# Down projection: high and low halves of the half-empty last inner chunk packed into one matmul for two of the seven operands

A Trainium2 kernel in raw Bass, reviewed for correctness before it was run.

## The reference

~~~python
import numpy as np
import jax
import jax.numpy as jnp
def _softmax(x, axis=-1):
    return jax.nn.softmax(x, axis=axis)
def _gelu(x):
    return jax.nn.gelu(x, approximate=True)
def _silu(x):
    return jax.nn.silu(x)
def _sigmoid(x):
    return jax.nn.sigmoid(x)
def _layernorm(x, axis=-1, eps=1e-05):
    m = jnp.mean(x, axis=axis, keepdims=True)
    v = jnp.var(x, axis=axis, keepdims=True)
    return (x - m) / jnp.sqrt(v + eps)
def _scatter_add(tgt, idx, src, axis=0):
    return tgt.at[idx].add(src)
def _segment_sum(src, seg, n):
    return jax.ops.segment_sum(src, seg, n)
kernel_name = 'mk_adaln_ffn_d2_seqx_r4_d31ccf'
def setup_inputs(seed: int=0):
    np.random.seed(seed)
    _w = jnp.asarray
    def _rec_inputs():
        import jax
        import jax.numpy as jnp
        _rk = jax.random.key(seed)
        x = -7.109e-05 + 0.9999 * jax.random.normal(jax.random.fold_in(_rk, 1), (32, 64, 1024), jnp.float32)
        _lenS = 64 - jax.random.randint(jax.random.fold_in(_rk, 7), (32,), 0, max(1, 64 // 4) + 1, jnp.int32)
        _lenS2 = 64 - jax.random.randint(jax.random.fold_in(_rk, 8), (32,), 0, max(1, 64 // 4) + 1, jnp.int32)
        itok_B_0_15 = jax.random.randint(jax.random.fold_in(_rk, 11), (32,), 0, 16, jnp.int32)
        itok_B_3_7 = jax.random.randint(jax.random.fold_in(_rk, 12), (32,), 3, 8, jnp.int32)
        return (x, itok_B_0_15, itok_B_3_7)
    x, itok_B_0_15, itok_B_3_7 = _rec_inputs()
    def _L0_cond_setup():
        import jax, jax.numpy as jnp
        import numpy as np
        NUM_CONDITIONS = 16
        IN_CH = 64
        OUT_CH = 64
        B = 64
        T = 1024
        key = jax.random.key(seed)
        k_x, k_w, k_c = jax.random.split(key, 3)
        x = jax.random.normal(k_x, (B, IN_CH, T), dtype=jnp.float32)
        bound = float(np.sqrt(6.0 / IN_CH))
        weights = jax.random.uniform(k_w, (NUM_CONDITIONS, IN_CH, OUT_CH), dtype=jnp.float32, minval=-bound, maxval=bound)
        condition = jax.random.randint(k_c, (B,), 0, NUM_CONDITIONS, dtype=jnp.int64)
        return {'x': x, 'weights': weights, 'condition': condition}
    _L0_cond_all = _L0_cond_setup()
    _L0_cond_in = {k: v for k, v in _L0_cond_all.items() if k in ('weights',)}
    del _L0_cond_all
    def _L0_ffn_setup():
        import jax, jax.numpy as jnp
        import numpy as np
        B, S, IN, OUT = (4, 512, 1024, 1024)
        E, K, R = (8, 2, 16)
        CAP_FACTOR = 3.0
        ALPHA = 1.0 / R
        LN_EPS = 1e-05
        key = jax.random.key(seed)
        ks = jax.random.split(key, 6)
        return {'x': jax.random.normal(ks[0], (B, S, IN), dtype=jnp.float32), 'weight': jax.random.normal(ks[1], (OUT, IN), dtype=jnp.float32) * 0.02, 'lora_A': jax.random.normal(ks[2], (E, IN, R), dtype=jnp.float32) / np.sqrt(R), 'lora_B': jax.random.normal(ks[3], (E, R, OUT), dtype=jnp.float32) * 0.02, 'gw1': jax.random.normal(ks[4], (4 * E, IN), dtype=jnp.float32) * 0.02, 'gb1': jnp.zeros((4 * E,), dtype=jnp.float32), 'ln_gamma': jnp.ones((4 * E,), dtype=jnp.float32), 'ln_beta': jnp.zeros((4 * E,), dtype=jnp.float32), 'gw2': jax.random.normal(ks[5], (E, 4 * E), dtype=jnp.float32) * 0.02, 'gb2': jnp.zeros((E,), dtype=jnp.float32)}
    _L0_ffn_all = _L0_ffn_setup()
    _L0_ffn_in = {k: v for k, v in _L0_ffn_all.items() if k in ('weight', 'lora_A', 'lora_B', 'gw1', 'gb1', 'ln_gamma', 'ln_beta', 'gw2', 'gb2')}
    del _L0_ffn_all
    def _L1_cond_setup():
        import jax, jax.numpy as jnp
        import numpy as np
        MAX_LORAS, OUT, IN = (8, 1024, 1024)
        B, S = (4, 512)
        key = jax.random.key(seed)
        k1, k2, k3 = jax.random.split(key, 3)
        x = jax.random.normal(k1, (B, S, IN), dtype=jnp.float32)
        weight = jax.random.normal(k2, (MAX_LORAS, OUT, IN), dtype=jnp.float32) * 0.02
        adapter_ids = jax.random.randint(k3, (B,), 0, MAX_LORAS, dtype=jnp.int32)
        return {'x': x, 'weight': weight, 'adapter_ids': adapter_ids}
    _L1_cond_all = _L1_cond_setup()
    _L1_cond_in = {k: v for k, v in _L1_cond_all.items() if k in ('weight',)}
    del _L1_cond_all
    def _L1_ffn_setup():
        import jax, jax.numpy as jnp
        import numpy as np
        EPS = 1e-05
        def _bitlinear(x, w):
            scale = jnp.mean(jnp.abs(w))
            q = jnp.round(jnp.clip(w / (scale + EPS), -1.0, 1.0))
            deq = q * scale
            return x @ deq.T
        key = jax.random.key(seed)
        k1, k2, k3, k4 = jax.random.split(key, 4)
        B, S, H, I = (4, 512, 1024, 2752)
        return {'hidden_states': jax.random.normal(k1, (B, S, H), dtype=jnp.float32), 'w_gate': jax.random.normal(k2, (I, H), dtype=jnp.float32) * 0.02, 'w_up': jax.random.normal(k3, (I, H), dtype=jnp.float32) * 0.02, 'w_down': jax.random.normal(k4, (H, I), dtype=jnp.float32) * 0.02}
    _L1_ffn_all = _L1_ffn_setup()
    _L1_ffn_in = {k: v for k, v in _L1_ffn_all.items() if k in ('w_gate', 'w_up', 'w_down')}
    del _L1_ffn_all
    return {'x': x, 'itok_B_0_15': itok_B_0_15, 'itok_B_3_7': itok_B_3_7, 'L0_cond_weights': _L0_cond_in['weights'], 'L0_ffn_weight': _L0_ffn_in['weight'], 'L0_ffn_lora_A': _L0_ffn_in['lora_A'], 'L0_ffn_lora_B': _L0_ffn_in['lora_B'], 'L0_ffn_gw1': _L0_ffn_in['gw1'], 'L0_ffn_gb1': _L0_ffn_in['gb1'], 'L0_ffn_ln_gamma': _L0_ffn_in['ln_gamma'], 'L0_ffn_ln_beta': _L0_ffn_in['ln_beta'], 'L0_ffn_gw2': _L0_ffn_in['gw2'], 'L0_ffn_gb2': _L0_ffn_in['gb2'], 'L1_cond_weight': _L1_cond_in['weight'], 'L1_ffn_w_gate': _L1_ffn_in['w_gate'], 'L1_ffn_w_up': _L1_ffn_in['w_up'], 'L1_ffn_w_down': _L1_ffn_in['w_down']}
def reference(x, itok_B_0_15, itok_B_3_7, L0_cond_weights, L0_ffn_weight, L0_ffn_lora_A, L0_ffn_lora_B, L0_ffn_gw1, L0_ffn_gb1, L0_ffn_ln_gamma, L0_ffn_ln_beta, L0_ffn_gw2, L0_ffn_gb2, L1_cond_weight, L1_ffn_w_gate, L1_ffn_w_up, L1_ffn_w_down):
    import jax
    import jax.numpy as jnp
    def _L0_cond_ref(x, weights, condition):
        import jax, jax.numpy as jnp
        import numpy as np
        NUM_CONDITIONS = 16
        IN_CH = 64
        OUT_CH = 64
        B = 64
        T = 1024
        W = weights[condition]
        return jnp.einsum('bct,bcd->bdt', x, W)
    def _L0_ffn_ref(x, weight, lora_A, lora_B, gw1, gb1, ln_gamma, ln_beta, gw2, gb2):
        import jax, jax.numpy as jnp
        import numpy as np
        B, S, IN, OUT = (4, 512, 1024, 1024)
        E, K, R = (8, 2, 16)
        CAP_FACTOR = 3.0
        ALPHA = 1.0 / R
        LN_EPS = 1e-05
        orig_shape = x.shape
        xf = x.reshape(-1, orig_shape[-1])
        N = xf.shape[0]
        capacity = int(CAP_FACTOR * N / E)
        h = xf @ gw1.T + gb1
        mu = jnp.mean(h, axis=-1, keepdims=True)
        var = jnp.mean((h - mu) ** 2, axis=-1, keepdims=True)
        h = (h - mu) * jax.lax.rsqrt(var + LN_EPS) * ln_gamma + ln_beta
        h = jax.nn.relu(h)
        gates = h @ gw2.T + gb2
        top_v, top_i = jax.lax.top_k(gates, K)
        top_g = jax.nn.softmax(top_v, axis=-1)
        onehot = (top_i[..., None] == jnp.arange(E)).astype(xf.dtype)
        counts = onehot.sum(axis=0)
        allowed = (counts <= capacity).astype(xf.dtype)
        w = jnp.einsum('nke,nk,ke->ne', onehot, top_g, allowed)
        main = xf @ weight.T
        tmp = jnp.einsum('ni,eir->enr', xf, lora_A)
        tmp = tmp * w.T[:, :, None]
        lora = jnp.einsum('enr,ero->no', tmp, lora_B) * ALPHA
        out = main + lora
        return out.reshape(*orig_shape[:-1], weight.shape[0])
    def _L1_cond_ref(x, weight, adapter_ids):
        import jax, jax.numpy as jnp
        import numpy as np
        MAX_LORAS, OUT, IN = (8, 1024, 1024)
        B, S = (4, 512)
        w = weight[adapter_ids]
        return jnp.einsum('bsi,boi->bso', x, w)
    def _L1_ffn_ref(hidden_states, w_gate, w_up, w_down):
        import jax, jax.numpy as jnp
        import numpy as np
        EPS = 1e-05
        def _bitlinear(x, w):
            scale = jnp.mean(jnp.abs(w))
            q = jnp.round(jnp.clip(w / (scale + EPS), -1.0, 1.0))
            deq = q * scale
            return x @ deq.T
        gate = _bitlinear(hidden_states, w_gate)
        up = _bitlinear(hidden_states, w_up)
        inter = gate * up
        out = _bitlinear(inter, w_down)
        return out
    x = x + _L0_ffn_ref(_L0_cond_ref(x, L0_cond_weights, itok_B_0_15), L0_ffn_weight, L0_ffn_lora_A, L0_ffn_lora_B, L0_ffn_gw1, L0_ffn_gb1, L0_ffn_ln_gamma, L0_ffn_ln_beta, L0_ffn_gw2, L0_ffn_gb2)
    x = x + _L1_ffn_ref(_L1_cond_ref(x, L1_cond_weight, itok_B_3_7), L1_ffn_w_gate, L1_ffn_w_up, L1_ffn_w_down)
    return x
_drawn_inputs = setup_inputs
def setup_inputs(seed=0):
    import zlib
    import numpy as np
    out = dict(_drawn_inputs(seed))
    spreads = {'L0_ffn_gb1': (0.0, 0.8),
     'L0_ffn_ln_gamma': (1.0, 0.6),
     'L0_ffn_ln_beta': (0.0, 0.8),
     'L0_ffn_gb2': (0.0, 0.318)}
    factors = {'L0_ffn_lora_A': 3.082, 'L0_ffn_lora_B': 3.096, 'L0_ffn_gw1': 3.433, 'L0_ffn_gw2': 3.559}
    for name, (base, spread) in spreads.items():
        noise = np.random.default_rng([zlib.crc32(name.encode()), seed]).standard_normal(out[name].shape)
        drawn = base * np.exp(spread * noise) if base else spread * noise
        out[name] = jnp.asarray(drawn.astype(out[name].dtype))
    for name, factor in factors.items():
        out[name] = (out[name] * factor).astype(out[name].dtype)
    return out
~~~

## The kernel before

This version passed the check below.

Parts that the change does not touch are left out, as marked.

~~~python
from contextlib import ExitStack
import concourse.bass as bass
from concourse import mybir
F32 = mybir.dt.float32
F16 = mybir.dt.float16
I8 = mybir.dt.int8
I32 = mybir.dt.int32
U8 = mybir.dt.uint8
I16 = mybir.dt.int16
ALU = mybir.AluOpType
ACT = mybir.ActivationFunctionType
X = mybir.AxisListType.X
ds = bass.ds
P = 128
NB, SEQ, D = 32, 64, 1024
NTOK = NB * SEQ
NT = NTOK // P
KC = D // P
H = D // 2
E, R, GH = 8, 16, 32
ER = E * R
CAPACITY = 3 * NTOK // E
NADP = 8
NSLOT = (NB + NADP) // 2
INNER = 2752
IC = (INNER + P - 1) // P
LAST = INNER - (IC - 1) * P
GRP = 512
HALF = GRP // 2
NP = IC // 2
NG = NTOK // GRP
TPG = GRP // P
READ_DUMMY, WRITE_DUMMY, SECOND_DUMMY = NB, NB + 2, NB + 3
ACT_COLS = (NB + 4) * SEQ
ACT_SCALE = 2.0 ** 4
WGT_SCALE = 2.0 ** 10
PROD = ACT_SCALE * WGT_SCALE
INTER_SCALE = 2.0 ** 4
ROUND = 1.5 * 2.0 ** 23 + 15360.0
BITS = 15360.0
LN_EPS = 1e-5
Q_EPS = 1e-5
QT = NT // 4
PIECE_G = 1280
NPIECE_G = -(-INNER * D // P // PIECE_G)
NMIX = 8
MIX_PAIR = (1, 0, 1, 0, 1, 0, 1, 0, 1, 2, 0, 1, 2, 0, 1, 2)
NGATE = 4
W0_PAIR = (3, 2, 3, 2, 3, 2, 0, 3)
FACTORS_AT = 6
NPIECE = 24
NBUF = 6
PIECE = -(-INNER * D // P * 2 // NPIECE)
F_PERM, F_POS, F_READ, F_WRITE, F_SECOND, F_RANK, F_ADP, F_CUM, F_USED, F_NEXT, F_COND = \
    0, 32, 64, 84, 104, 124, 144, 152, 160, 161, 181
NFIELD = 213
GATE_STEPS = ((1, 0, 0, True), (3, 3, 2, True), (4, 4, 1, True), (5, 5, 3, True),
              (2, 1, 0, False), (6, 2, 2, False), (0, 6, 3, False))
STEPS = ((1, 0, 0, True), (3, 3, 2, True), (4, 4, 1, True), (5, 5, 3, True),
         (0, 1, 0, False), (6, 2, 2, False), (2, 6, 3, False))
def build_program(nc, x, adapter_id, cond_id, cond_w, w0, lora_a, lora_b, gw1, gb1, ln_g, ln_b, gw2, gb2,
                  w1, w_gate, w_up, w_down, out):
    ctx = ExitStack()
    with ctx:
        def sb(name, shape, dt):
            return ctx.enter_context(nc.sbuf_tensor(name, shape, dt))
        def sem(name):
            return ctx.enter_context(nc.semaphore(name))
        w1s_dram = nc.dram_tensor("w1s_scratch", [NADP, KC, P, 2 * D], F16, kind="Internal").ap()
        x1_dram = nc.dram_tensor("x1_scratch", [NTOK, D], F32, kind="Internal").ap()
        wa_dram = nc.dram_tensor("wa_scratch", [NP, P, 2, 7 * H], F16, kind="Internal").ap()
        wb_dram = nc.dram_tensor("wb_scratch", [7, P, NP, H], F16, kind="Internal").ap()
# ... lines 73 to 164 left out
        pair = [ctx.enter_context(nc.psum_tensor(f"pair{i}", [P, D], F32)) for i in range(4)]
# ... lines 166 to 248 left out
        st_ready = sem("st_ready")
        inter_high = sem("inter_high")
        inter_low = sem("inter_low")
        step_loaded = [sem(f"step_loaded{i}") for i in range(2)]
# ... lines 253 to 282 left out
        def wait_if(eng, sem, n):
            if not isinstance(n, int) or n > 0:
                eng.wait_ge(sem, n)
        def at(a, i):
            if isinstance(i, int):
                return a[:, i]
            names = "bcd"[:len(a.shape) - 2]
# ... lines 290 to 298 left out
        def load_q(eng, p, h, n, last=False):
            rows, cols = ((IC - 1) * P, LAST) if last else ((p + h * NP) * P, P)
            for kind, src in enumerate((w_gate, w_up)):
                if last:
                    eng.wait_ge(q_turned[0], n - 1)
                    eng.dma_start(wq_gate[h][(LAST, 0)[kind]:(P, LAST)[kind], :], src[rows:rows + LAST, :])\
                       .then_inc(wq_loaded[h], 16)
                    continue
                if not isinstance(p, int) or n >= 2:
                    eng.wait_ge(q_turned[kind], n - 1)
                eng.dma_start((wq_gate, wq_up)[kind][h], src[ds(rows, cols), :])\
                   .then_inc(wq_loaded[2 * kind + h], 16)
            if not isinstance(p, int) or n >= 2:
                eng.wait_ge(q_turned[2], n - 1)
            eng.dma_start(wq_down[h].rearrange("p (t i) -> p t i", t=KC)[:, :, 0:cols],
                          wd_view[:, :, ds((p + h * NP - 1) * P + P, cols)]).then_inc(wq_loaded[4 + h], 16)
        def store_wa(eng, p, h, n):
            eng.wait_ge(wa_ready, n + 1)
            eng.dma_start(wa_dram[ds(p, 1), :, h].rearrange("a p n -> (a p) n"),
                          wa[h][:, 1:8, :].rearrange("p a b -> p (a b)")).then_inc(wa_stored[h], 16)
        def store_wb(eng, p):
            eng.wait_ge(wb_ready, p + 1)
            eng.dma_start(wb_dram[:, :, ds(p, 1), :].rearrange("o p a d -> p o (a d)"), wd[:, 0:7, :])\
               .then_inc(wb_stored, 16)
        def bank(s, i):
            return pair[2 * s + i // 2][:, (i % 2) * H:(i % 2 + 1) * H]
        NPREP0 = KC
        INDEX_ALL = 8
        def gate_bank(t):
            return pair[(2, 2, 1)[t % 3]][:, (0, H, H)[t % 3]:(0, H, H)[t % 3] + ER + GH]
        def halves_at(a, p0, p1):
            return [a[:, :, ds(p * SEQ, SEQ)] for p in (p0, p1)]
        def piece_cols(p):
            return slice(p * PIECE_G, min((p + 1) * PIECE_G, INNER * D // P))
        FIRST_OPTIONAL = NSLOT - 3
        def piece_size(p):
            last = NPIECE // 2 - 1
            return PIECE if p % (last + 1) < last else INNER * D // P - last * PIECE
        def loads(t):
            return 16 * (t + 3)
        def stores(t):
            return 16 * t
        block = ctx.enter_context(nc.Block())
        @block.sync
        def _(sp):
            def load_w(rows, r, slot):
                if isinstance(r, int) and r < NPREP0:
                    wait_if(sp, w_transposed, r - 3)
                else:
                    sp.wait_ge(w_low, r - 3)
                sp.dma_start(w_nat[slot], rows).then_inc(w_loaded[slot], 16)
            def load_pair(dst, done, t):
                b0 = field(sp, F_PERM, 2 * t, NB - 1)
                b1 = field(sp, F_PERM, 2 * t + 1, NB - 1)
                sp.dma_start(dst[0:SEQ, :], x_rows[ds(b0 * SEQ, SEQ), :]).then_inc(done, 16)
                sp.dma_start(dst[SEQ:P, :], x_rows[ds(b1 * SEQ, SEQ), :]).then_inc(done, 16)
            def load_mix(t):
                wait_if(sp, y_done, t - NMIX + 1)
                sp.dma_start(mix_nat[t % NMIX], x_rows[t * P:(t + 1) * P, :]).then_inc(mix_loaded[t % NMIX], 16)
            def load_w0(r):
                load_w(w0[r * P:(r + 1) * P, :], r, r % 4)
# ... lines 360 to 389 left out
            def layer0(i):
                for s in range(2):
                    t = 2 * i + s
                    sp.wait_ge(acc_released, t - 1)
                    load_pair(x_nat[s], x_loaded[s], t)
                    if isinstance(t, int) and t == 12:
                        load_rank(0)
                    used = field(sp, F_USED, 0, NADP)
# ... lines 398 to 439 left out
                store_wa(sp, p - 1, 1, 2 * p - 1)
            load_q(sp, NP - 1, 0, IC - 2)
            store_wa(sp, NP - 2, 0, IC - 4)
            load_q(sp, NP - 1, 1, IC - 1, last=True)
            store_wb(sp, NP - 2)
            store_wa(sp, NP - 2, 1, IC - 3)
            store_wb(sp, NP - 1)
            def load_products(q, o):
                wait_if(sp, step_done, q - 1)
                sp.dma_start(ring_b[(q + 1) % 2], wb_dram[o]).then_inc(step_loaded[(q + 1) % 2], 16)
            def load_unit(q, u, s):
                sp.wait_ge(step_done, q - 1)
                sp.dma_start(ring[s], wa_dram[ds(u, 1)].rearrange("a p h n -> (a p) (h n)"))\
                  .then_inc(step_loaded[s], 16)
            def load_res(g):
                for tt in range(TPG):
                    if tt == 0:
                        sp.wait_ge(inter_low, NP * (g + 1))
                    wait_if(sp, out_stored[tt], 32 * g)
                    sp.dma_start(res[tt], x1_dram[(TPG * g + tt) * P:(TPG * g + tt + 1) * P, :])\
                      .then_inc(res_loaded[tt], 16)
            def store_out(g, tt, done, n):
                m = TPG * g + tt
                b0 = field(sp, F_PERM, 2 * m, NB - 1)
                b1 = field(sp, F_PERM, 2 * m + 1, NB - 1)
                sp.wait_ge(done, n)
                sp.dma_start(out_rows[ds(b0 * SEQ, SEQ), :], res[tt][0:SEQ, :]).then_inc(out_stored[tt], 16)
                sp.dma_start(out_rows[ds(b1 * SEQ, SEQ), :], res[tt][SEQ:P, :]).then_inc(out_stored[tt], 16)
            sp.wait_ge(wb_stored, 16 * NP)
            for kind in range(3):
                sp.wait_ge(q_turned[kind], IC - kind % 2)
            for s in range(2):
                sp.wait_ge(x1_stored[s], 16 * NT // 2)
            for g in range(NG):
                q0 = 18 * g
                if g == 0:
                    load_products(0, STEPS[0][1])
# ... lines 477 to 504 left out
        def _(pool):
# ... lines 506 to 548 left out
            pool.wait_ge(q_turned[2], IC - 2)
            pool.memset(chunked(wq_down[1])[:, :, LAST:P], 0.0).then_inc(zeroed, 1)
            def low_inter(g, u, s):
                pool.wait_ge(inter_high, g * NP + u + 1)
                pool.tensor_tensor(at(iop[:, 1], u), st[s][:, 0:7], at(iop[:, 0], u), ALU.subtract)\
                    .then_inc(inter_low, 1)
# ... lines 555 to 560 left out
        def _(pe):
# ... lines 562 to 728 left out
            def linear_t(k, s):
                pe.wait_ge(z_copied_a, k + 1)
                pe.wait_ge(z_copied_v, k + 1)
                pe.wait_ge(x1_low, NT) if isinstance(k, int) and k == 0 else wait_if(pe, z_low, k)
                transpose8(pair[2], z_nat[s], ident).then_inc(z_transposed, 1)
            pe.wait_ge(consts_ready, 9)
# ... lines 735 to 764 left out
            def gate_part(n, s, dst, first):
                pe.wait_ge(q_out[0], n + 1)
                pe.wait_ge(q_out[1], n + 1)
                wait_if(pe, prod_done, n - 1)
                for k in range(KC):
                    for a in range(2):
# ... lines 771 to 813 left out
            def last_part(dst, g):
                for k in range(KC):
                    for a in range(2):
                        mm = pe.matmul(dst, w_both[:, k], act_t[:, a, k, g * GRP:(g + 1) * GRP],
                                       start=(k == 0 and a == 0), stop=(k == KC - 1 and a == 1))
                mm.then_inc(gu_done, 1)
            def unit(g, i, s, alone=False):
                base = NP * (g - 1) + 2 * i + s
                s_bank = (s + g) % 2
                pe.wait_ge(step_loaded[s], 16 * i + 16 * (9 * g - 5 + s))
                if isinstance(i, int) and i == 0:
                    pe.wait_ge(t_low, 4 * g)
                    pe.wait_ge(out21_done, 2 * g - 1 + s)
                else:
                    pe.wait_ge(inter1_done, base - 1)
                for j in range(7):
                    o_a, o_b, b, opens = GATE_STEPS[j]
                    if j == 4:
                        pe.wait_ge(p1_copied, base + 1)
                    if j == 5 and alone:
                        pe.wait_ge(u2_done, base + 1)
                        last_part(bank(s_bank, 1), g)
# ... lines 836 to 839 left out
                    for h in ((0,) if alone else (1, 0)):
                        for k in range(KC // 2):
                            moving = token_op(g, o_b, k)
                            for a in range(2):
                                mm = pe.matmul(bank(s_bank, b)[:, (1 - h) * HALF:(2 - h) * HALF],
                                               ring_a[s][:, h, o_a, k], moving[a],
                                               start=(opens and (h == 1 or alone) and k == 0 and a == 0),
                                               stop=((not opens or b == 1) and h == 0 and k == KC // 2 - 1
                                                     and a == 1),
                                               skip_group_check=True)
                    mm.then_inc(gs_done if j < 6 else step_done, 1)
            def down(g):
                for j in range(7):
                    o_a, o_b, b, opens = STEPS[j]
                    q = 18 * g + j
                    r = (q + 1) % 2
                    pe.wait_ge(step_loaded[r], 16 * (q // 2 + 1))
                    for part in ((range(0, NP - 1), range(NP - 1, NP)) if j == 0 else (range(NP),)):
                        for tp in range(2):
                            s_bank = (NP + g + tp) % 2
                            if j == 0 and part[0] == 0 and tp == 0:
                                pe.wait_ge(inter_low, NP * g + NP - 1)
                                if g == 0:
                                    for kind in range(3):
                                        pe.wait_ge(q_out[kind], IC - kind % 2)
                            if j == 0 and part[0] == 0 and tp == 1:
                                if g == 0:
                                    pe.wait_ge(prod_done, IC)
                                else:
                                    pe.wait_ge(inter1_done, NP * g)
                                    pe.wait_ge(prod_done, IC + g)
                            if j == 0 and part[0] > 0 and tp == 0:
                                pe.wait_ge(inter_low, NP * g + NP)
                            if j == 4:
                                pe.wait_ge(dp1_copied, 2 * g + tp + 1)
                            if j == 5:
                                pe.wait_ge(du5_done, 2 * g + tp + 1)
                            if j == 6:
                                pe.wait_ge(out22_done, 2 * g + tp + 1)
                            for p in part:
                                for a in range(2):
                                    mm = pe.matmul(bank(s_bank, b), iop[:, a, p, o_a, tp * P:(tp + 1) * P],
                                                   ring_b[r][:, p], start=(opens and p == 0 and a == 0),
                                                   stop=(not opens or b == 1) and p == NP - 1 and a == 1,
                                                   skip_group_check=True)
                            if part[-1] == NP - 1:
                                mm.then_inc(dn_done if tp == 0 else step_done, 1)
            pe.wait_ge(z_low, NSLOT)
            turn_q(2, 0, 1)
            gate_up(1, 1)
            with loop(pe, 1, NP - 1) as i:
                turn_q(2 * i + 1, 1, i)
                gate_up(2 * i, 0)
                turn_q(2 * i + 2, 0, i + 1)
                gate_up(2 * i + 1, 1)
            turn_q(IC - 1, 1, NP - 1, (2, 0))
            gate_up(IC - 2, 0)
            pe.wait_ge(q_out[0], IC)
            pe.wait_ge(prod_done, IC - 2)
            last_part(pair[0][:, H:D], 0)
            down(0)
            for g in range(1, NG):
# ... lines 902 to 909 left out
        def _(act):
# ... lines 911 to 943 left out
            def gate_sqrt(quarter):
                act.wait_ge(var_ready, quarter + 1)
                part = slice(quarter * QT, (quarter + 1) * QT)
                act.activation(row[:, 2, part], row[:, 1, part], ACT.Sqrt).then_inc(gate_std, 1)
            gate_flat = w_gate.rearrange("a b -> (a b)").rearrange("(p n) -> p n", p=P)
            def load_gate(p):
                cols = piece_cols(p)
                wait_if(act, gate_summed, p - NGATE + 1)
                act.dma_start(stat_gate[p % NGATE][:, 0:cols.stop - cols.start], gate_flat[:, cols])\
                   .then_inc(gate_loaded[p % NGATE], 16)
            def sum_gate(p):
                cols = piece_cols(p)
                tile = stat_gate[p % NGATE][:, 0:cols.stop - cols.start]
                act.wait_ge(gate_loaded[p % NGATE], 16 * (p // NGATE) + 16)
                act.activation(tile, tile, ACT.Abs, accum_out=stat_g[:, p:p + 1]).then_inc(gate_summed, 1)
# ... lines 959 to 1089 left out
            def round_q(n, h, p):
                last = isinstance(n, int) and n == IC - 1
                for kind in (2, 0) if last else ((1, 2), (1, 2, 0))[h]:
                    act.wait_ge(clipped[kind], n + 1)
                    tile = (wq_gate[h], wq_up[h], wq_down[h])[kind]
                    scale = inv_both if last and kind == 0 else inv[:, kind:kind + 1]
                    act.activation(tile, tile, ACT.Copy, bias=ROUND, scale=scale)\
                       .then_inc(rounded[kind] if kind else rounded_odd, 1)
            def store_q(n, h, p, kinds=(2, 0, 1)):
                for kind in kinds:
                    act.wait_ge(q_turned[kind], n + 1)
                    src = q_bank(n, kind).bitcast(I16).rearrange("p (a b) -> p a b", a=2)
                    if kind == 0 and (not isinstance(n, int) or n >= 2):
                        act.wait_ge(gu_done, n - 1)
                        act.wait_ge(wa_stored[h], 16 * p)
                    if kind == 2 and h == 0:
                        wait_if(act, wb_stored, 16 * p)
                    if kind < 2:
                        dst = wa[h][:, 2 - 2 * kind:4 - 2 * kind]
                    else:
                        dst = wd[:, 0:8:7] if h == 0 else wd[:, 1:3]
                    act.activation(dst, src, ACT.Copy, bias=-BITS).then_inc(q_out[kind], 1)
            def store_last():
# ... lines 1113 to 1116 left out
            def evacuate(m, c, p):
                if c % 2 == 1:
                    store_q(m + 1, 0, p + 1, (0, 1))
                    if not isinstance(m, int) or 1 < m < IC - 2:
                        round_q(m + 2, 1, p + 1)
                    store_q(m + 1, 0, p + 1, (2,))
                else:
                    if isinstance(m, int) and m == IC - 2:
                        store_last()
                    elif not isinstance(m, int) or m < IC - 1:
                        store_q(m + 1, 1, p)
                    if not isinstance(m, int) or m < IC - 2:
                        round_q(m + 2, 0, p + 1)
            def scale_gate(n, s):
                act.wait_ge(gu_done, n + 1)
                wait_if(act, prod_done, n - 1)
                act.activation(gate_s[s], pair[0][:, s * H:(s + 1) * H], ACT.Copy, scale=inter_c[:, 0:1])                   .then_inc(gate_scaled, 1)
            def scale_last(g, dst, src):
                act.wait_ge(gu_done, IC + g)
                act.wait_ge(prod_done, IC + g - 2 if g == 0 else IC + g - 1)
                act.activation(dst, src, ACT.Copy, scale=inter_c[0:LAST, 0:1]).then_inc(gate_scaled, 1)
            def high_inter(g, u, s):
                act.wait_ge(st_ready, g * NP + u + 1)
                act.activation(at(iop[:, 0], u), st[s][:, 0:7], ACT.Copy).then_inc(inter_high, 1)
            def copy_p1(g, u, s):
                base = NP * (g - 1) + u
                act.wait_ge(gs_done, 6 * base + 1)
                wait_if(act, u2_done, base)
                act.activation(p1_s, bank((s + g) % 2, 0), ACT.Copy).then_inc(p1_copied, 1)
            def last_p1(g):
                base = NP * g - 1
                act.wait_ge(gs_done, 6 * base + 1)
                act.wait_ge(u2_done, base)
                act.activation(p1_s[:, HALF:GRP], bank(g % 2, 0)[:, HALF:GRP], ACT.Copy).then_inc(p1_copied, 1)
            def down(g):
                for tp in range(2):
                    if tp == 0:
                        act.wait_ge(dn_done, 7 * g + 1)
                    else:
                        act.wait_ge(step_done, 18 * g + 1)
                    if g == 0 and tp == 0:
                        for h in range(2):
                            act.wait_ge(wa_stored[h], 16 * (NP - h))
# ... lines 1160 to 1210 left out
            for m in range(17, IC + 1):
                if m < IC:
                    scale_gate(m - 1, (m - 1) % 2)
                else:
                    scale_last(0, gate_s[1][0:LAST], pair[0][LAST:P, H:D])
                if m < IC - 1:
                    evacuate(m, m % 2, m // 2)
# ... lines 1218 to 1240 left out
        def _(v):
# ... lines 1242 to 1412 left out
            choose(p2, one2)
            v.tensor_tensor(gap, p2, p1, ALU.subtract).then_inc(gap_ready, 1)
            gthen(v.tensor_reduce(cnt[:, 0, :], one1.rearrange("p t e -> p e t"), X, ALU.add))
            v.tensor_reduce(cnt[:, 1, :], one2.rearrange("p t e -> p e t"), X, ALU.add).then_inc(count_ready, 1)
# ... lines 1417 to 1442 left out
            def residual(t, s, acc):
                v.wait_ge(main_done, t + 1)
                v.wait_ge(x_loaded[s], 32 * (t // 2 + 2) if isinstance(t, int) else 16 * t + 64 - 16 * s)
                wait_if(v, x1_stored[s], 8 * (t - s))
                v.scalar_tensor_tensor(out=x1_nat[s], in0=acc[:, :], scalar=1.0 / PROD, in1=x_nat[s],
# ... lines 1448 to 1493 left out
                    v.tensor_scalar(wq_gate[h], wq_gate[h], clip_both, nclip_both, ALU.min, ALU.max)\
                     .then_inc(clipped[0], 1)
                    v.wait_ge(zeroed, 1)
                for kind in (2,) if last else range(3):
                    tile = (wq_gate[h], wq_up[h], wq_down[h])[kind]
                    v.wait_ge(wq_loaded[2 * kind + h], 16 * p + 16)
                    v.tensor_scalar(tile, tile, clip[:, kind:kind + 1], nclip[:, kind:kind + 1], ALU.min, ALU.max)                     .then_inc(clipped[kind], 1)
                if h == 0:
                    v.wait_ge(clipped[0], n + 1)
                    v.tensor_scalar(wq_gate[h], wq_gate[h], inv[:, 0:1], ROUND, ALU.mult, ALU.add)\
                     .then_inc(rounded[0], 1)
            def turn_b(p):
                v.wait_ge(q_out[2], 2 * p + 2)
                v.tensor_tensor(wd[:, 3], wd[:, 7], wd[:, 0], ALU.subtract).then_inc(wb_step, 1)
                v.tensor_tensor(wd[:, 5], wd[:, 2], wd[:, 7], ALU.subtract).then_inc(wb_step, 1)
                v.wait_ge(wb_step, 3 * p + 2)
                v.tensor_tensor(wd[:, 4], wd[:, 5], wd[:, 0], ALU.add).then_inc(wb_step, 1)
                v.wait_ge(wb_step, 3 * p + 3)
                v.tensor_tensor(wd[:, 6], wd[:, 1], wd[:, 4], ALU.subtract).then_inc(wb_ready, 1)
            def low_inter(u, s):
                v.wait_ge(inter_high, u + 1)
                v.tensor_tensor(at(iop[:, 1], u), st[s][:, 0:7], at(iop[:, 0], u), ALU.subtract).then_inc(inter_low, 1)
            def turn_a(n, h):
                t = wa[h]
                v.wait_ge(q_out[0], n + 1)
                v.wait_ge(q_out[1], n + 1)
                v.tensor_tensor(t[:, 4], t[:, 0], t[:, 1], ALU.add).then_inc(wa_step, 1)
                v.tensor_tensor(t[:, 6], t[:, 2], t[:, 0], ALU.subtract).then_inc(wa_step, 1)
                v.wait_ge(wa_step, 3 * n + 2)
                v.tensor_tensor(t[:, 5], t[:, 4], t[:, 2], ALU.subtract).then_inc(wa_step, 1)
                v.wait_ge(wa_step, 3 * n + 3)
                v.tensor_tensor(t[:, 7], t[:, 3], t[:, 5], ALU.subtract).then_inc(wa_ready, 1)
            def inter_sums(s, steps):
                t = st[s]
                v.tensor_tensor(t[:, 3], t[:, 7], t[:, 2], ALU.add).then_inc(st_step, 1)
                v.tensor_tensor(t[:, 5], t[:, 1], t[:, 7], ALU.subtract).then_inc(st_step, 1)
                v.wait_ge(st_step, steps + 2)
                v.tensor_tensor(t[:, 4], t[:, 3], t[:, 1], ALU.subtract).then_inc(st_step, 1)
                v.wait_ge(st_step, steps + 3)
                v.tensor_tensor(t[:, 6], t[:, 0], t[:, 4], ALU.subtract).then_inc(st_ready, 1)
            def product(n, h, p, s):
                v.wait_ge(gate_scaled, n + 1)
                if h == 0:
                    wait_if(v, inter_low, p - 1)
                dst = st[s][:, 1:8:6] if h == 0 else st[s][:, 0:3:2]
                v.tensor_tensor(dst, pair[1][:, h * H:(h + 1) * H].rearrange("p (a b) -> p a b", a=2),
                                gate_s[h].rearrange("p (a b) -> p a b", a=2), ALU.mult).then_inc(prod_done, 1)
                if h == 1:
                    v.wait_ge(prod_done, n + 1)
                    inter_sums(s, 3 * p)
            def product_last(g, up, gate, dst):
                v.memset(st[0][LAST:P, 0:3:2], 0.0).then_inc(stat_step, 1)
                v.wait_ge(gate_scaled, IC + g)
                v.tensor_tensor(dst, up, gate, ALU.mult).then_inc(prod_done, 1)
            def last_unit(g):
                u = NP - 1
# ... lines 1550 to 1560 left out
                v.wait_ge(c22_step, 2 * base + 1)
                v.tensor_tensor(c22, d, c22, ALU.add).then_inc(c22_step, 1)
                product_last(g, bank(g % 2, 1)[0:LAST, :].rearrange("p (a b) -> p a b", a=2),
                             gate_s[1][0:LAST].rearrange("p (a b) -> p a b", a=2), st[0][0:LAST, 0:3:2])
                v.wait_ge(gs_done, 6 * base + 6)
                v.tensor_tensor(c12, c, u2, ALU.add).then_inc(c12_done, 1)
                v.wait_ge(c12_done, base + 1)
                v.wait_ge(c22_step, 2 * base + 2)
                v.scalar_tensor_tensor(out=st[0][:, 7], in0=c12, scalar=inter_c[:, 0:1], in1=c22,
                                       op0=ALU.mult, op1=ALU.mult).then_inc(st_step, 1)
                v.wait_ge(step_done, 18 * g - 10 + u)
                v.tensor_tensor(c21, d, u2, ALU.add).then_inc(c21_done, 1)
                v.wait_ge(c21_done, base + 1)
                v.scalar_tensor_tensor(out=st[0][:, 1], in0=a, scalar=inter_c[:, 0:1], in1=c21,
                                       op0=ALU.mult, op1=ALU.mult).then_inc(inter1_done, 1)
                v.wait_ge(st_step, steps + 1)
                v.wait_ge(inter1_done, base + 1)
                v.wait_ge(stat_step, 9 + g)
                v.wait_ge(prod_done, IC + g)
                inter_sums(0, steps + 1)
            def unit(g, i, s):
                u = 2 * i + s
                base = NP * (g - 1) + u
                a, b, c, d = [bank((s + g) % 2, j) for j in range(4)]
                steps = 3 * NP + 4 * base
                v.wait_ge(gs_done, 6 * base + 3)
                v.wait_ge(p1_copied, base + 1)
                v.tensor_tensor(u2_s, b, p1_s, ALU.add).then_inc(u2_done, 1)
                v.wait_ge(u2_done, base + 1)
                v.tensor_tensor(c22_s, c, u2_s, ALU.add).then_inc(c22_step, 1)
                v.wait_ge(gs_done, 6 * base + 4)
                v.wait_ge(c22_step, 2 * base + 1)
                v.tensor_tensor(c22_s, d, c22_s, ALU.add).then_inc(c22_step, 1)
                v.wait_ge(gs_done, 6 * base + 6)
                v.tensor_tensor(c12_s, c, u2_s, ALU.add).then_inc(c12_done, 1)
                if isinstance(i, int) and i == 0:
                    for tt in (2 * s, 2 * s + 1):
                        v.wait_ge(out_stored[tt], 32 * g)
                else:
                    v.wait_ge(inter_low, NP * g + u - 1)
                v.wait_ge(c12_done, base + 1)
                v.wait_ge(c22_step, 2 * base + 2)
                v.scalar_tensor_tensor(out=st[s][:, 2:8:5], in0=c12_s.rearrange("p (a b) -> p a b", a=2),
                                       scalar=inter_c[:, 0:1], in1=c22_s.rearrange("p (a b) -> p a b", a=2),
                                       op0=ALU.mult, op1=ALU.mult).then_inc(st_step, 1)
                v.wait_ge(step_done, 18 * g - 10 + u)
                v.tensor_tensor(c21_s, d, u2_s, ALU.add).then_inc(c21_done, 1)
                v.wait_ge(c21_done, base + 1)
                v.scalar_tensor_tensor(out=st[s][:, 0:2], in0=a.rearrange("p (a b) -> p a b", a=2),
                                       scalar=inter_c[:, 0:1], in1=c21_s.rearrange("p (a b) -> p a b", a=2),
                                       op0=ALU.mult, op1=ALU.mult).then_inc(inter1_done, 1)
                v.wait_ge(st_step, steps + 1)
                v.wait_ge(inter1_done, base + 1)
                inter_sums(s, steps + 1)
            def turn_t(g, k):
                n = 4 * g + k
                wait_if(v, t_high, n)
                cols = slice((g + 1) * GRP, (g + 2) * GRP)
                v.tensor_tensor(z32, act_t[:, 0, k::4, cols], act_t[:, 1, k::4, cols], ALU.add).then_inc(t_step, 1)
                v.wait_ge(t_step, 4 * n + 1)
                z11, z12, z21, z22 = [z32[:, q, r * HALF:(r + 1) * HALF] for q in range(2) for r in range(2)]
                v.tensor_tensor(t32[:, 0], z12, z11, ALU.subtract).then_inc(t_step, 1)
                v.tensor_tensor(t32[:, 2], z22, z12, ALU.subtract).then_inc(t_step, 1)
                v.wait_ge(t_step, 4 * n + 3)
                v.tensor_tensor(t32[:, 1], t32[:, 2], z11, ALU.add).then_inc(t_step, 1)
                v.wait_ge(t_step, 4 * n + 4)
                v.tensor_tensor(t32[:, 3], z21, t32[:, 1], ALU.subtract).then_inc(t_ready, 1)
                v.wait_ge(t_high, n + 1)
                own = slice(g * GRP, (g + 1) * GRP)
                v.tensor_tensor(act_t[:, 1, k::4, own], t32[:, :, :].rearrange("p (q a) c -> p q (a c)", q=2),
                                act_t[:, 0, k::4, own], ALU.subtract).then_inc(t_low, 1)
            def down(g):
                def wait_product(j, tp):
                    if tp == 0:
                        v.wait_ge(dn_done, 7 * g + j + 1)
                    else:
                        v.wait_ge(step_done, 18 * g + j + 1)
                def onto(dst, src):
                    return v.scalar_tensor_tensor(out=dst, in0=src, scalar=out_c[:, 0:1], in1=dst,
                                                  op0=ALU.mult, op1=ALU.add)
                if g < NG - 1:
                    if g == 0:
                        v.wait_ge(gu_done, IC)
                        for h in range(2):
                            v.wait_ge(wa_stored[h], 16 * (NP - h))
                    else:
                        v.wait_ge(step_done, 18 * g)
                    for k in range(KC // 2):
                        turn_t(g, k)
                banks = [[bank((NP + g + tp) % 2, j) for j in range(4)] for tp in range(2)]
                for tp in range(2):
                    n = 2 * g + tp
                    a, b, c, d = banks[tp]
                    wait_product(2, tp)
                    v.wait_ge(dp1_copied, n + 1)
                    v.tensor_tensor(du2[tp], b, dp1[tp], ALU.add).then_inc(du2_done, 1)
                    v.wait_ge(du2_done, n + 1)
                    v.tensor_tensor(du5[tp], c, du2[tp], ALU.add).then_inc(du5_done, 1)
                    v.wait_ge(res_loaded[tp], 16 * (g + 1))
                    v.wait_ge(res_loaded[tp + 2], 16 * (g + 1))
                    onto(res[tp][:, H:D], du2[tp]).then_inc(dmix_done, 1)
                    onto(res[tp + 2][:, 0:H], du2[tp]).then_inc(dmix_done, 1)
                    v.wait_ge(du5_done, n + 1)
                    onto(res[tp + 2][:, H:D], du5[tp]).then_inc(dmix_done, 1)
                for tp in range(2):
                    wait_product(3, tp)
                    v.wait_ge(dmix_done, 6 * g + 3 * tp + 3)
                    onto(res[tp + 2][:, H:D], banks[tp][3]).then_inc(out22_done, 1)
# ... lines 1669 to 1720 left out
            quantize(3, 1, 1)
            v.tensor_copy(scales[0:LAST, :, 3], scales[0:LAST, :, 1]).then_inc(stat_step, 1)
            v.tensor_copy(scales[LAST:P, :, 3], scales[LAST:P, :, 0]).then_inc(stat_step, 1)
            for m in range(1, 4):
                product(m - 1, (m - 1) % 2, (m - 1) // 2, (m - 1) // 2 % 2)
# ... lines 1726 to 1742 left out
            for m in range(16, IC + 1):
                if m < IC:
                    product(m - 1, (m - 1) % 2, (m - 1) // 2, (m - 1) // 2 % 2)
                else:
                    product_last(0, pair[0][0:LAST, H:D].rearrange("p (a b) -> p a b", a=2),
                                 gate_s[1][0:LAST].rearrange("p (a b) -> p a b", a=2), st[0][0:LAST, 0:3:2])
                    v.wait_ge(stat_step, 9)
                    v.wait_ge(prod_done, IC)
                    inter_sums(0, 3 * (NP - 1))
                if m < IC - 2:
# ... lines 1753 to 1769 left out
_INS = ['x', 'itok_B_3_7', 'itok_B_0_15', 'L0_cond_weights', 'L0_ffn_weight', 'L0_ffn_lora_A', 'L0_ffn_lora_B',
        'L0_ffn_gw1', 'L0_ffn_gb1', 'L0_ffn_ln_gamma', 'L0_ffn_ln_beta', 'L0_ffn_gw2', 'L0_ffn_gb2',
        'L1_cond_weight', 'L1_ffn_w_gate', 'L1_ffn_w_up', 'L1_ffn_w_down']
def kernel(**inputs):
# ... lines 1774 to 1779 left out
    for name in _INS:
        a = _np.ascontiguousarray(inputs[name])
        arrays[f"in_{name}"] = a
        args.append(nc.dram_tensor(f"in_{name}", a.shape, _mybir.dt.from_np(a.dtype), kind="ExternalInput").ap())
    args.append(nc.dram_tensor("out", (NB, SEQ, D), F32, kind="ExternalOutput").ap())
# ... lines 1785 to 1788 left out
~~~

## The change

The last inner chunk holds only 64 rows, so operands 0 and 2 of the final unit have zeros on partitions 64 to 127. The change puts the fp16 low part of rows 0 to 63 into those idle partitions of the high tile and repeats the matching weight rows in `wd` slots 1 and 6. One matmul then adds the high and low contributions, and the second pass for those operands is dropped. The `prod_done` counts are renumbered so that the packing step signals PE and the residual loads.

~~~diff
--- before.py
+++ after.py
@@ -337,8 +337,13 @@
         def loads(t):
             return 16 * (t + 3)
         def stores(t):
             return 16 * t
+        PACKED = (0, 2)
+        def multiplied(g):
+            return IC + 2 * g
+        def packed(g):
+            return IC + 2 * g + 1
         block = ctx.enter_context(nc.Block())
         @block.sync
         def _(sp):
             def load_w(rows, r, slot):
@@ -454,8 +459,9 @@
             def load_res(g):
                 for tt in range(TPG):
                     if tt == 0:
                         sp.wait_ge(inter_low, NP * (g + 1))
+                        sp.wait_ge(prod_done, packed(g))
                     wait_if(sp, out_stored[tt], 32 * g)
                     sp.dma_start(res[tt], x1_dram[(TPG * g + tt) * P:(TPG * g + tt + 1) * P, :])\
                       .then_inc(res_loaded[tt], 16)
             def store_out(g, tt, done, n):
@@ -866,22 +872,24 @@
                                 if g == 0:
                                     pe.wait_ge(prod_done, IC)
                                 else:
                                     pe.wait_ge(inter1_done, NP * g)
-                                    pe.wait_ge(prod_done, IC + g)
+                                    pe.wait_ge(prod_done, multiplied(g))
                             if j == 0 and part[0] > 0 and tp == 0:
                                 pe.wait_ge(inter_low, NP * g + NP)
                             if j == 4:
+                                pe.wait_ge(prod_done, packed(g))
                                 pe.wait_ge(dp1_copied, 2 * g + tp + 1)
                             if j == 5:
                                 pe.wait_ge(du5_done, 2 * g + tp + 1)
                             if j == 6:
                                 pe.wait_ge(out22_done, 2 * g + tp + 1)
                             for p in part:
-                                for a in range(2):
+                                n = 1 if o_a in PACKED and p == NP - 1 else 2
+                                for a in range(n):
                                     mm = pe.matmul(bank(s_bank, b), iop[:, a, p, o_a, tp * P:(tp + 1) * P],
                                                    ring_b[r][:, p], start=(opens and p == 0 and a == 0),
-                                                   stop=(not opens or b == 1) and p == NP - 1 and a == 1,
+                                                   stop=(not opens or b == 1) and p == NP - 1 and a == n - 1,
                                                    skip_group_check=True)
                             if part[-1] == NP - 1:
                                 mm.then_inc(dn_done if tp == 0 else step_done, 1)
             pe.wait_ge(z_low, NSLOT)
@@ -1132,9 +1140,9 @@
                 wait_if(act, prod_done, n - 1)
                 act.activation(gate_s[s], pair[0][:, s * H:(s + 1) * H], ACT.Copy, scale=inter_c[:, 0:1])                   .then_inc(gate_scaled, 1)
             def scale_last(g, dst, src):
                 act.wait_ge(gu_done, IC + g)
-                act.wait_ge(prod_done, IC + g - 2 if g == 0 else IC + g - 1)
+                act.wait_ge(prod_done, IC - 2 if g == 0 else packed(g - 1))
                 act.activation(dst, src, ACT.Copy, scale=inter_c[0:LAST, 0:1]).then_inc(gate_scaled, 1)
             def high_inter(g, u, s):
                 act.wait_ge(st_ready, g * NP + u + 1)
                 act.activation(at(iop[:, 0], u), st[s][:, 0:7], ACT.Copy).then_inc(inter_high, 1)
@@ -1508,9 +1516,14 @@
                 v.tensor_tensor(wd[:, 5], wd[:, 2], wd[:, 7], ALU.subtract).then_inc(wb_step, 1)
                 v.wait_ge(wb_step, 3 * p + 2)
                 v.tensor_tensor(wd[:, 4], wd[:, 5], wd[:, 0], ALU.add).then_inc(wb_step, 1)
                 v.wait_ge(wb_step, 3 * p + 3)
-                v.tensor_tensor(wd[:, 6], wd[:, 1], wd[:, 4], ALU.subtract).then_inc(wb_ready, 1)
+                if isinstance(p, int) and p == NP - 1:
+                    v.tensor_tensor(wd[:, 6], wd[:, 1], wd[:, 4], ALU.subtract).then_inc(wb_step, 1)
+                    v.wait_ge(wb_step, 3 * p + 4)
+                    v.tensor_copy(wd[LAST:P, 1:7:5], wd[0:LAST, 1:7:5]).then_inc(wb_ready, 1)
+                else:
+                    v.tensor_tensor(wd[:, 6], wd[:, 1], wd[:, 4], ALU.subtract).then_inc(wb_ready, 1)
             def low_inter(u, s):
                 v.wait_ge(inter_high, u + 1)
                 v.tensor_tensor(at(iop[:, 1], u), st[s][:, 0:7], at(iop[:, 0], u), ALU.subtract).then_inc(inter_low, 1)
             def turn_a(n, h):
@@ -1575,10 +1588,15 @@
                                        op0=ALU.mult, op1=ALU.mult).then_inc(inter1_done, 1)
                 v.wait_ge(st_step, steps + 1)
                 v.wait_ge(inter1_done, base + 1)
                 v.wait_ge(stat_step, 9 + g)
-                v.wait_ge(prod_done, IC + g)
+                v.wait_ge(prod_done, multiplied(g))
                 inter_sums(0, steps + 1)
+            def pack_low(g):
+                v.wait_ge(inter_high, NP * (g + 1))
+                cols = slice(PACKED[0], PACKED[1] + 1, PACKED[1] - PACKED[0])
+                v.tensor_tensor(iop[LAST:P, 0, NP - 1, cols], st[0][0:LAST, cols], iop[0:LAST, 0, NP - 1, cols],
+                                ALU.subtract).then_inc(prod_done, 1)
             def unit(g, i, s):
                 u = 2 * i + s
                 base = NP * (g - 1) + u
                 a, b, c, d = [bank((s + g) % 2, j) for j in range(4)]
@@ -1644,10 +1662,14 @@
                         for h in range(2):
                             v.wait_ge(wa_stored[h], 16 * (NP - h))
                     else:
                         v.wait_ge(step_done, 18 * g)
-                    for k in range(KC // 2):
+                    turn_t(g, 0)
+                    pack_low(g)
+                    for k in range(1, KC // 2):
                         turn_t(g, k)
+                else:
+                    pack_low(g)
                 banks = [[bank((NP + g + tp) % 2, j) for j in range(4)] for tp in range(2)]
                 for tp in range(2):
                     n = 2 * g + tp
                     a, b, c, d = banks[tp]
~~~

## The check

The check is the build for the chip, then a run in the instruction-level simulator with its race detector on. The run must end, and the outputs must be finite and agree with the reference within bounds. The ways it can end:

A. it passes
B. a data race: two accesses to the same memory (SBUF, PSUM or DRAM) that nothing orders, a PSUM bank conflict among them
C. a semaphore race: a wait that different increments can meet, or an increment or clear that is not ordered with a wait and can change what the wait sees
D. deadlock or hang: instructions wait on each other for ever, whether the build finds the cycle, the simulator stops, or the run times out
E. NaN or inf turns up in an output or on the way
F. wrong values: finite, but they differ from the reference by more than the check allows
G. a read of memory that was never written or still holds another tile's data, or an access out of bounds
H. the build refuses the kernel: no space, an operand or instruction that the hardware rules do not allow, or a check of the builder such as low-precision accumulation
I. the chip stops the program with an error

## The review, before the run

**Algebra and indices.** INNER = 2752 gives IC = 22, LAST = 64 and NP = 11. `product` writes h=1 results to `st[s][:, 0:3:2]`, and `product_last` zeroes `st[0][LAST:P, 0:3:2]`, so slots 0 and 2 really are empty above partition 63. `STEPS` pairs operand 0 with weight 1 and operand 2 with weight 6. `wd[LAST:P, 1:7:5]` covers exactly slots 1 and 6, and no other step uses those weights. High and low rows then meet equal weights, so the values are right.

**Weight copy.** It follows `v.wait_ge(wb_step, 3 * p + 4)`, so `wd[:, 6]` is complete and the read of `wd[:, 1]` is over. `wb_ready` still rises once per p, and `store_wb` waits for it. Safe.

**Flags.** With n = 1, `stop` falls on `a == n - 1`; `start` needs `opens`, which is false for operands 0 and 2. Safe.

**Counts of `prod_done`.** Group 0 gives 22 products, then pack gives 23 = `packed(0)`. `product_last(1)` gives 24 = `multiplied(1)`, then pack gives 25 = `packed(1)`. All increments come from v, in order. `scale_last` now waits `packed(g - 1)`, which covers the previous product. Safe.

**Hardware rules.** Both inputs of the new `tensor_tensor` start at partition 0 and the output starts at 64. The two inputs share a quadrant, as the Trainium skill's page "VectorE: DVE Perf Modes" asks. Safe.

**Consumers of the packed tile.** PE waits `packed(g)` at j == 4, before operand 0; operand 2 comes later, at j == 6. `load_res` waits `packed(g)` before it loads, which keeps `st` intact if `res` shares its space. Safe.

**Deadlock.** `pack_low` needs `inter_high` and, before the last group, `turn_t(g, 0)`. Step 5 already needed all the `turn_t` calls through `du5_done`. No new cycle is visible, though parts of the act stream are not shown.

**The other reader of the high tile.** This place deserves the least trust. `pack_low` writes `iop[LAST:P, 0, NP - 1, cols]` after only `v.wait_ge(inter_high, NP * (g + 1))`. Pool's `low_inter(g, u, s)` reads `at(iop[:, 0], u)`, which is all 128 partitions and all seven slots. For u = NP-1 it waits for that same value: `pool.wait_ge(inter_high, g * NP + u + 1)`. One act increment therefore releases both a Pool read and a Vector write of partitions 64 to 127, slots 0 and 2. Pool's completion is `inter_low` at NP * (g + 1), and `pack_low` does not wait for it.

Other paths give no order for the last group:
- For g = 3, v runs `last_unit(3)`, whose `inter_sums` raises `st_ready`, then the `else` branch calls `pack_low(3)` at once.
- Act needs that `st_ready` before `inter_high` reaches 44, and Pool needs the 44. No earlier wait on v can therefore cover Pool's read.
- PE waits `inter_low` in `down`, but v meets `dn_done` only after `pack_low`.

For g = 1 and 2, `turn_t(g, 0)` may bring an order through `t_high`, if act raises it after its `dn_done` wait. That does not help g = 3. For g = 0 the Vector engine has its own `low_inter`, probably earlier in its own stream.

The numbers would survive. A late Pool read only spoils `iop[LAST:P, 1, NP - 1]` in slots 0 and 2, and PE no longer reads those. The accesses are still unordered, and they should overlap in time: Pool has 7 × 512 elements per partition to process against 2 × 512 for v. Waiting for `inter_low` at NP * (g + 1) in `pack_low` would order them.

Chances: A 12%, B 79%, C 2%, D 3%, E 0.5%, F 1.5%, G 0.5%, H 1%, I 0.5%.

Forecast: B

## The result

The version failed with a data race.

~~~text
RaceCondition: Single-core race (core 0)
WRITE(region_w) without proper synchronization with prior op READ(region_w) which is Pool instruction #90, but this WRITE is only synchronized with Pool instructions through #88.
Prior Instruction I-2750 :  PL TensorTensor wait:S[inter_high]>=22 out=[dt.float16@region_w_set+37632:[[40960, 128], [1, 1792]]] in=[dt.float32@region_q_set+12800:[[16896, 128], [1, 1792]], dt.float16@region_w_set+17920:[[40960, 128], [1, 1792]]] op=AluOpType.subtract  update:S[inter_low]++1
Current Instruction I-16322 : DVE TensorTensor wait:S[inter_high]>=22 out=[dt.float16@region_w_set+2639360:[[40960, 64], [512, 2], [1, 256]]] in=[dt.float32@region_q_set+12800:[[16896, 64], [512, 2], [1, 256]], dt.float16@region_w_set+17920:[[40960, 64], [512, 2], [1, 256]]] op=AluOpType.subtract  update:S[prod_done]++1
~~~

## The repair

A later version passed the same check. Against the failing version:

~~~diff
--- before.py
+++ after.py
@@ -1586,19 +1586,19 @@
                 v.wait_ge(c21_done, base + 1)
                 v.scalar_tensor_tensor(out=st[0][:, 1], in0=a, scalar=inter_c[:, 0:1], in1=c21,
                                        op0=ALU.mult, op1=ALU.mult).then_inc(inter1_done, 1)
                 v.wait_ge(st_step, steps + 1)
                 v.wait_ge(inter1_done, base + 1)
                 v.wait_ge(stat_step, 9 + g)
                 v.wait_ge(prod_done, multiplied(g))
                 inter_sums(0, steps + 1)
             def pack_low(g):
-                v.wait_ge(inter_high, NP * (g + 1))
+                v.wait_ge(inter_low, NP * (g + 1))
                 cols = slice(PACKED[0], PACKED[1] + 1, PACKED[1] - PACKED[0])
                 v.tensor_tensor(iop[LAST:P, 0, NP - 1, cols], st[0][0:LAST, cols], iop[0:LAST, 0, NP - 1, cols],
                                 ALU.subtract).then_inc(prod_done, 1)
             def unit(g, i, s):
                 u = 2 * i + s
                 base = NP * (g - 1) + u
                 a, b, c, d = [bank((s + g) % 2, j) for j in range(4)]
                 steps = 3 * NP + 4 * base
                 v.wait_ge(gs_done, 6 * base + 3)
~~~

## Why

**The fault.** The cause is the wait in `pack_low`: `v.wait_ge(inter_high, NP * (g + 1))`. It proves that ScalarE has written the high tile of the last unit. It does not prove that Pool has finished reading that tile. Pool's `low_inter` starts on the same value, `pool.wait_ge(inter_high, g * NP + u + 1)`, and reads `at(iop[:, 0], u)` whole.

**Which trip.** Both instructions in the message wait for `inter_high` >= 22. With NP = 11, `pack_low` waits 11 × (g + 1), so this is g = 1. Pool's 1 × 11 + u + 1 = 22 gives u = 10, the last unit.

**Which bytes.** Pool's second input starts at offset 17920, which is 10 × 1792, with 128 partitions and 7 × 256 = 1792 elements each. The Vector output starts at 2639360 = 64 × 40960 + 17920, so at partition 64 of the same tile. Its pattern `[512, 2], [1, 256]` covers slots 0 and 2. All of it lies inside Pool's read.

**Order of events.**
1. `inter_sums` at the end of `last_unit(1)` raises `st_ready` to 22.
2. ScalarE's `high_inter` passes and raises `inter_high` to 22.
3. That one increment lets Pool start reading partitions 0 to 127. It also satisfies the wait of `pack_low(1)`, which v reaches after `turn_t(1, 0)`.
4. Pool reports its read only through `inter_low`, and no wait on v before the write covers that increment.

The message says the write is ordered with Pool only through #88, while the read is #90. Reusing `st[0]` in unit 10 requires Pool to be done with unit 8. The matching wait in `unit` is `v.wait_ge(inter_low, NP * g + u - 1)`, which for u = 10 is 20: the 11 of group 0 plus units 0 to 8. If each Pool unit counts as one instruction, unit 8 is #88 and unit 10 is #90. The corresponding line of `last_unit` is left out, so this step is an inference.

**The repair.** It changes one line, to `v.wait_ge(inter_low, NP * (g + 1))`. For g = 1, the value 22 arrives only when Pool's unit 10 completes, so the write comes after the read. ScalarE's write of the high tile stays ordered as well, because Pool itself waited for `inter_high`. This is a real order and not a silenced check, and the repaired version passed.

The rest of the change stayed as it was: the `prod_done` renumbering, the weight copy in `turn_b`, the single matmul pass and the wait in `load_res`. None of it has to do with this fault.

**What stays open.** The run names only the pair at g = 1. It does not show whether g = 2 and g = 3 would also have been reported. Group 0 depends on calls to v's own `low_inter` that are left out. No comparison of the failing version's output with the reference is shown.

## On a chip

Probably no wrong result on a chip: a late Pool read could only spoil `iop[LAST:P, 1, NP - 1]` in slots 0 and 2, and with `n = 1` PE no longer reads those rows. The Trainium skill's page "SBUF — State Buffer" says that a Vector instruction with two SBUF inputs and a GpSimd instruction that reads SBUF exclude each other, but not which goes first, so the order would still be open. This rests on the code and that page; no chip run is shown.

## The review in hindsight

The forecast was right. The deciding step was to list every reader of the high tile, not only the one the change had in mind, and to see that "One act increment therefore releases both a Pool read and a Vector write". The fix it named is the line of the repair.

Three details were weaker. The review argued chiefly from g = 3 and allowed that "For g = 1 and 2, `turn_t(g, 0)` may bring an order through `t_high`"; the run reports g = 1, so that path gave no order there.

The sizes "7 × 512 elements per partition" and "2 × 512" are double the true ones. `product` views H = 512 columns with `a=2`, so a slot of `st` holds 256, and the message shows 1792 and 2 × 256.

The claim that the two accesses "should overlap in time" was also not needed. The missing order is enough for the detector, and the shared port would make the two instructions take turns on a chip.

## What to carry to other kernels

When a change writes in place into a tile that other engines read, list every reader and wait on the semaphore each reader raises when it finishes. A wait on the producer's semaphore orders the write after the producer, not after those who read what it wrote; if a reader waits for the same value, the reader and the new writer are released together. Count which earlier waits on the writing engine cover that reader: here they reached Pool's #88, and the read was #90. The detector can stop a kernel even where the disturbed values are never used.
